# Attention softmax: dividing the probability normalisation between two engines and reordering the per-tile ScalarE and VectorE work

A Trainium2 kernel in raw Bass, reviewed for correctness before it was run.

## The reference

~~~python
import numpy as np
import jax
import jax.numpy as jnp
def _softmax(x, axis=-1):
    return jax.nn.softmax(x, axis=axis)
def _gelu(x):
    return jax.nn.gelu(x, approximate=True)
def _silu(x):
    return jax.nn.silu(x)
def _sigmoid(x):
    return jax.nn.sigmoid(x)
def _layernorm(x, axis=-1, eps=1e-05):
    m = jnp.mean(x, axis=axis, keepdims=True)
    v = jnp.var(x, axis=axis, keepdims=True)
    return (x - m) / jnp.sqrt(v + eps)
def _scatter_add(tgt, idx, src, axis=0):
    return tgt.at[idx].add(src)
def _segment_sum(src, seg, n):
    return jax.ops.segment_sum(src, seg, n)
kernel_name = 'mk_gnn_preln_d2_gnn_r8_5f0a21'
def setup_inputs(seed: int=0):
    np.random.seed(seed)
    _w = jnp.asarray
    def _rec_inputs():
        import jax
        import jax.numpy as jnp
        _gk = jax.random.key(seed)
        x = -0.0002949 + 1 * jax.random.normal(jax.random.fold_in(_gk, 1), (1250, 512), jnp.float32)
        src = jax.random.randint(jax.random.fold_in(_gk, 2), (20000,), 0, 1250, jnp.int32)
        dst = jax.random.randint(jax.random.fold_in(_gk, 3), (20000,), 0, 1250, jnp.int32)
        _o = jnp.argsort(dst, stable=True)
        src = src[_o]
        dst = dst[_o]
        edge_type_2 = jax.random.randint(jax.random.fold_in(_gk, 12), (20000,), 0, 2, jnp.int32)
        node_vec1 = jax.random.uniform(jax.random.fold_in(_gk, 13), (1250, 1), jnp.float32, 0.0, 0.999957)
        return (x, src, dst, edge_type_2, node_vec1)
    x, src, dst, edge_type_2, node_vec1 = _rec_inputs()
    def _L0_gnn_setup():
        import jax, jax.numpy as jnp
        import numpy as np
        N_NODES = 40962
        LATENT_DIM = 512
        N_EDGES = 81924
        NUM_BLOCKS = 4
        NUM_HEADS = 4
        NUM_FREQ = 32
        BASE_PERIOD = 16
        NOISE_EMB_DIM = 16
        EPS = 1e-05
        def _cond_layer_norm(x, cond, sw, sb, bw, bb):
            mu = jnp.mean(x, axis=-1, keepdims=True)
            var = jnp.var(x, axis=-1, keepdims=True)
            xn = (x - mu) * jax.lax.rsqrt(var + EPS)
            scale = cond @ sw + sb
            bias = cond @ bw + bb
            return xn * (1.0 + scale) + bias
        def _sparse_attention(x, src, dst, wq, bq, wk, bk, wv, bv, wo, bo):
            N, D = x.shape
            H, Dh = (NUM_HEADS, D // NUM_HEADS)
            q = (x @ wq + bq).reshape(N, H, Dh) * Dh ** (-0.5)
            k = (x @ wk + bk).reshape(N, H, Dh)
            v = (x @ wv + bv).reshape(N, H, Dh)
            scores = jnp.einsum('ehd,ehd->eh', q[src], k[dst])
            smax = jax.ops.segment_max(scores, src, num_segments=N)
            ex = jnp.exp(scores - smax[src])
            denom = jax.ops.segment_sum(ex, src, num_segments=N)
            attn = ex / denom[src]
            out = jax.ops.segment_sum(attn[:, :, None] * v[dst], src, num_segments=N)
            return out.reshape(N, D) @ wo + bo
        def _forward(x, edge_index, noise_levels, f_w1, f_b1, f_w2, f_b2, s1_w, s1_b, b1_w, b1_b, wq, bq, wk, bk, wv, bv, wo, bo, s2_w, s2_b, b2_w, b2_b, m_w1, m_b1, m_w2, m_b2):
            src, dst = (edge_index[0], edge_index[1])
            freqs = jnp.arange(1, NUM_FREQ + 1, dtype=x.dtype) * (2.0 * np.pi / BASE_PERIOD)
            ph = noise_levels * freqs
            emb = jnp.concatenate([jnp.sin(ph), jnp.cos(ph)], axis=-1)
            cond = jax.nn.silu(emb @ f_w1 + f_b1) @ f_w2 + f_b2
            for i in range(NUM_BLOCKS):
                y = _cond_layer_norm(x, cond, s1_w[i], s1_b[i], b1_w[i], b1_b[i])
                y = _sparse_attention(y, src, dst, wq[i], bq[i], wk[i], bk[i], wv[i], bv[i], wo[i], bo[i])
                x = x + y
                y = _cond_layer_norm(x, cond, s2_w[i], s2_b[i], b2_w[i], b2_b[i])
                y = jax.nn.relu(y @ m_w1[i] + m_b1[i]) @ m_w2[i] + m_b2[i]
                x = x + y
            return x
        key = jax.random.key(seed)
        ks = jax.random.split(key, 20)
        def w(k, shape, s=0.02):
            return jax.random.normal(k, shape, dtype=jnp.float32) * s
        D, B, C = (LATENT_DIM, NUM_BLOCKS, NOISE_EMB_DIM)
        z = lambda *s: jnp.zeros(s, jnp.float32)
        return {'latent_mesh_nodes': jax.random.normal(ks[0], (N_NODES, D), dtype=jnp.float32), 'edge_index': jax.random.randint(ks[1], (2, N_EDGES), 0, N_NODES, dtype=jnp.int32), 'noise_levels': jax.random.uniform(ks[2], (N_NODES, 1), dtype=jnp.float32), 'f_w1': w(ks[3], (2 * NUM_FREQ, C)), 'f_b1': z(C), 'f_w2': w(ks[4], (C, C)), 'f_b2': z(C), 's1_w': w(ks[5], (B, C, D)), 's1_b': z(B, D), 'b1_w': w(ks[6], (B, C, D)), 'b1_b': z(B, D), 'wq': w(ks[7], (B, D, D)), 'bq': z(B, D), 'wk': w(ks[8], (B, D, D)), 'bk': z(B, D), 'wv': w(ks[9], (B, D, D)), 'bv': z(B, D), 'wo': w(ks[10], (B, D, D)), 'bo': z(B, D), 's2_w': w(ks[11], (B, C, D)), 's2_b': z(B, D), 'b2_w': w(ks[12], (B, C, D)), 'b2_b': z(B, D), 'm_w1': w(ks[13], (B, D, D)), 'm_b1': z(B, D), 'm_w2': w(ks[14], (B, D, D)), 'm_b2': z(B, D)}
    _L0_gnn_all = _L0_gnn_setup()
    _L0_gnn_in = {k: v for k, v in _L0_gnn_all.items() if k in ('f_w1', 'f_b1', 'f_w2', 'f_b2', 's1_w', 's1_b', 'b1_w', 'b1_b', 'wq', 'bq', 'wk', 'bk', 'wv', 'bv', 'wo', 'bo', 's2_w', 's2_b', 'b2_w', 'b2_b', 'm_w1', 'm_b1', 'm_w2', 'm_b2')}
    del _L0_gnn_all
    def _L1_gnn_setup():
        import jax, jax.numpy as jnp
        import numpy as np
        NUM_RELATIONS = 2
        NUM_BASES = 30
        HIDDEN = 512
        N_NODES = 1250
        N_EDGES = 20000
        def rgcn_gate_layer(x, row, col, edge_type, basis, att, gate_w, root, bias):
            H = x.shape[1]
            w = jnp.einsum('rb,bio->rio', att, basis)
            x_j = x[col]
            msgs = []
            for r in range(NUM_RELATIONS):
                gate = jax.nn.sigmoid(x_j @ gate_w[r, :, 0])
                msgs.append(gate[:, None] * x_j @ w[r])
            msg = jnp.where((edge_type == 0)[:, None], msgs[0], msgs[1])
            agg = jax.ops.segment_sum(msg, row, num_segments=x.shape[0])
            return agg + x @ root + bias
        key = jax.random.key(seed)
        ks = jax.random.split(key, 16)
        H, R, B = (HIDDEN, NUM_RELATIONS, NUM_BASES)
        bound = 1.0 / np.sqrt(B * H)
        u = lambda k, shape: jax.random.uniform(k, shape, jnp.float32, -bound, bound)
        inp = {'x': jax.random.normal(ks[0], (N_NODES, H), jnp.float32), 'edge_index': jax.random.randint(ks[1], (2, N_EDGES), 0, N_NODES, jnp.int32), 'edge_type': jax.random.randint(ks[2], (N_EDGES,), 0, R, jnp.int32), 'basis1': u(ks[3], (B, H, H)), 'att1': u(ks[4], (R, B)), 'gate_w1': u(ks[5], (R, H, 1)), 'root1': u(ks[6], (H, H)), 'bias1': u(ks[7], (H,)), 'basis2': u(ks[8], (B, H, H)), 'att2': u(ks[9], (R, B)), 'gate_w2': u(ks[10], (R, H, 1)), 'root2': u(ks[11], (H, H)), 'bias2': u(ks[12], (H,))}
        return inp
    _L1_gnn_all = _L1_gnn_setup()
    _L1_gnn_in = {k: v for k, v in _L1_gnn_all.items() if k in ('basis1', 'att1', 'gate_w1', 'root1', 'bias1', 'basis2', 'att2', 'gate_w2', 'root2', 'bias2')}
    del _L1_gnn_all
    return {'x': x, 'src': src, 'dst': dst, 'edge_type_2': edge_type_2, 'node_vec1': node_vec1, 'L0_gnn_f_w1': _L0_gnn_in['f_w1'], 'L0_gnn_f_b1': _L0_gnn_in['f_b1'], 'L0_gnn_f_w2': _L0_gnn_in['f_w2'], 'L0_gnn_f_b2': _L0_gnn_in['f_b2'], 'L0_gnn_s1_w': _L0_gnn_in['s1_w'], 'L0_gnn_s1_b': _L0_gnn_in['s1_b'], 'L0_gnn_b1_w': _L0_gnn_in['b1_w'], 'L0_gnn_b1_b': _L0_gnn_in['b1_b'], 'L0_gnn_wq': _L0_gnn_in['wq'], 'L0_gnn_bq': _L0_gnn_in['bq'], 'L0_gnn_wk': _L0_gnn_in['wk'], 'L0_gnn_bk': _L0_gnn_in['bk'], 'L0_gnn_wv': _L0_gnn_in['wv'], 'L0_gnn_bv': _L0_gnn_in['bv'], 'L0_gnn_wo': _L0_gnn_in['wo'], 'L0_gnn_bo': _L0_gnn_in['bo'], 'L0_gnn_s2_w': _L0_gnn_in['s2_w'], 'L0_gnn_s2_b': _L0_gnn_in['s2_b'], 'L0_gnn_b2_w': _L0_gnn_in['b2_w'], 'L0_gnn_b2_b': _L0_gnn_in['b2_b'], 'L0_gnn_m_w1': _L0_gnn_in['m_w1'], 'L0_gnn_m_b1': _L0_gnn_in['m_b1'], 'L0_gnn_m_w2': _L0_gnn_in['m_w2'], 'L0_gnn_m_b2': _L0_gnn_in['m_b2'], 'L1_gnn_basis1': _L1_gnn_in['basis1'], 'L1_gnn_att1': _L1_gnn_in['att1'], 'L1_gnn_gate_w1': _L1_gnn_in['gate_w1'], 'L1_gnn_root1': _L1_gnn_in['root1'], 'L1_gnn_bias1': _L1_gnn_in['bias1'], 'L1_gnn_basis2': _L1_gnn_in['basis2'], 'L1_gnn_att2': _L1_gnn_in['att2'], 'L1_gnn_gate_w2': _L1_gnn_in['gate_w2'], 'L1_gnn_root2': _L1_gnn_in['root2'], 'L1_gnn_bias2': _L1_gnn_in['bias2']}
def reference(x, src, dst, edge_type_2, node_vec1, L0_gnn_f_w1, L0_gnn_f_b1, L0_gnn_f_w2, L0_gnn_f_b2, L0_gnn_s1_w, L0_gnn_s1_b, L0_gnn_b1_w, L0_gnn_b1_b, L0_gnn_wq, L0_gnn_bq, L0_gnn_wk, L0_gnn_bk, L0_gnn_wv, L0_gnn_bv, L0_gnn_wo, L0_gnn_bo, L0_gnn_s2_w, L0_gnn_s2_b, L0_gnn_b2_w, L0_gnn_b2_b, L0_gnn_m_w1, L0_gnn_m_b1, L0_gnn_m_w2, L0_gnn_m_b2, L1_gnn_basis1, L1_gnn_att1, L1_gnn_gate_w1, L1_gnn_root1, L1_gnn_bias1, L1_gnn_basis2, L1_gnn_att2, L1_gnn_gate_w2, L1_gnn_root2, L1_gnn_bias2):
    import jax
    import jax.numpy as jnp
    def _L0_gnn_ref(latent_mesh_nodes, edge_index, noise_levels, f_w1, f_b1, f_w2, f_b2, s1_w, s1_b, b1_w, b1_b, wq, bq, wk, bk, wv, bv, wo, bo, s2_w, s2_b, b2_w, b2_b, m_w1, m_b1, m_w2, m_b2):
        import jax, jax.numpy as jnp
        import numpy as np
        N_NODES = 40962
        LATENT_DIM = 512
        N_EDGES = 81924
        NUM_BLOCKS = 4
        NUM_HEADS = 4
        NUM_FREQ = 32
        BASE_PERIOD = 16
        NOISE_EMB_DIM = 16
        EPS = 1e-05
        def _cond_layer_norm(x, cond, sw, sb, bw, bb):
            mu = jnp.mean(x, axis=-1, keepdims=True)
            var = jnp.var(x, axis=-1, keepdims=True)
            xn = (x - mu) * jax.lax.rsqrt(var + EPS)
            scale = cond @ sw + sb
            bias = cond @ bw + bb
            return xn * (1.0 + scale) + bias
        def _sparse_attention(x, src, dst, wq, bq, wk, bk, wv, bv, wo, bo):
            N, D = x.shape
            H, Dh = (NUM_HEADS, D // NUM_HEADS)
            q = (x @ wq + bq).reshape(N, H, Dh) * Dh ** (-0.5)
            k = (x @ wk + bk).reshape(N, H, Dh)
            v = (x @ wv + bv).reshape(N, H, Dh)
            scores = jnp.einsum('ehd,ehd->eh', q[src], k[dst])
            smax = jax.ops.segment_max(scores, src, num_segments=N)
            ex = jnp.exp(scores - smax[src])
            denom = jax.ops.segment_sum(ex, src, num_segments=N)
            attn = ex / denom[src]
            out = jax.ops.segment_sum(attn[:, :, None] * v[dst], src, num_segments=N)
            return out.reshape(N, D) @ wo + bo
        def _forward(x, edge_index, noise_levels, f_w1, f_b1, f_w2, f_b2, s1_w, s1_b, b1_w, b1_b, wq, bq, wk, bk, wv, bv, wo, bo, s2_w, s2_b, b2_w, b2_b, m_w1, m_b1, m_w2, m_b2):
            src, dst = (edge_index[0], edge_index[1])
            freqs = jnp.arange(1, NUM_FREQ + 1, dtype=x.dtype) * (2.0 * np.pi / BASE_PERIOD)
            ph = noise_levels * freqs
            emb = jnp.concatenate([jnp.sin(ph), jnp.cos(ph)], axis=-1)
            cond = jax.nn.silu(emb @ f_w1 + f_b1) @ f_w2 + f_b2
            for i in range(NUM_BLOCKS):
                y = _cond_layer_norm(x, cond, s1_w[i], s1_b[i], b1_w[i], b1_b[i])
                y = _sparse_attention(y, src, dst, wq[i], bq[i], wk[i], bk[i], wv[i], bv[i], wo[i], bo[i])
                x = x + y
                y = _cond_layer_norm(x, cond, s2_w[i], s2_b[i], b2_w[i], b2_b[i])
                y = jax.nn.relu(y @ m_w1[i] + m_b1[i]) @ m_w2[i] + m_b2[i]
                x = x + y
            return x
        return _forward(latent_mesh_nodes, edge_index, noise_levels, f_w1, f_b1, f_w2, f_b2, s1_w, s1_b, b1_w, b1_b, wq, bq, wk, bk, wv, bv, wo, bo, s2_w, s2_b, b2_w, b2_b, m_w1, m_b1, m_w2, m_b2)
    def _L1_gnn_ref(x, edge_index, edge_type, basis1, att1, gate_w1, root1, bias1, basis2, att2, gate_w2, root2, bias2):
        import jax, jax.numpy as jnp
        import numpy as np
        NUM_RELATIONS = 2
        NUM_BASES = 30
        HIDDEN = 512
        N_NODES = 1250
        N_EDGES = 20000
        def rgcn_gate_layer(x, row, col, edge_type, basis, att, gate_w, root, bias):
            H = x.shape[1]
            w = jnp.einsum('rb,bio->rio', att, basis)
            x_j = x[col]
            msgs = []
            for r in range(NUM_RELATIONS):
                gate = jax.nn.sigmoid(x_j @ gate_w[r, :, 0])
                msgs.append(gate[:, None] * x_j @ w[r])
            msg = jnp.where((edge_type == 0)[:, None], msgs[0], msgs[1])
            agg = jax.ops.segment_sum(msg, row, num_segments=x.shape[0])
            return agg + x @ root + bias
        row, col = (edge_index[0], edge_index[1])
        h = jax.nn.relu(rgcn_gate_layer(x, row, col, edge_type, basis1, att1, gate_w1, root1, bias1))
        out = rgcn_gate_layer(h, row, col, edge_type, basis2, att2, gate_w2, root2, bias2)
        return out
    edge_index = jnp.stack([src, dst])
    h = jnp.maximum(_layernorm(x, axis=-1), 0.0)
    x = x + _L0_gnn_ref(h, edge_index, node_vec1, L0_gnn_f_w1, L0_gnn_f_b1, L0_gnn_f_w2, L0_gnn_f_b2, L0_gnn_s1_w, L0_gnn_s1_b, L0_gnn_b1_w, L0_gnn_b1_b, L0_gnn_wq, L0_gnn_bq, L0_gnn_wk, L0_gnn_bk, L0_gnn_wv, L0_gnn_bv, L0_gnn_wo, L0_gnn_bo, L0_gnn_s2_w, L0_gnn_s2_b, L0_gnn_b2_w, L0_gnn_b2_b, L0_gnn_m_w1, L0_gnn_m_b1, L0_gnn_m_w2, L0_gnn_m_b2)
    h = jnp.maximum(_layernorm(x, axis=-1), 0.0)
    x = x + _L1_gnn_ref(h, edge_index, edge_type_2, L1_gnn_basis1, L1_gnn_att1, L1_gnn_gate_w1, L1_gnn_root1, L1_gnn_bias1, L1_gnn_basis2, L1_gnn_att2, L1_gnn_gate_w2, L1_gnn_root2, L1_gnn_bias2)
    return x
_drawn_inputs = setup_inputs
def setup_inputs(seed=0):
    import zlib
    import numpy as np
    out = dict(_drawn_inputs(seed))
    spreads = {'L0_gnn_f_b1': (0.0, 0.8),
     'L0_gnn_f_b2': (0.0, 0.8),
     'L0_gnn_s1_b': (0.0, 0.737),
     'L0_gnn_b1_b': (0.0, 0.288),
     'L0_gnn_bq': (0.0, 0.8),
     'L0_gnn_bk': (0.0, 2.0),
     'L0_gnn_bv': (0.0, 0.1),
     'L0_gnn_bo': (0.0, 0.1),
     'L0_gnn_s2_b': (0.0, 0.448),
     'L0_gnn_b2_b': (0.0, 0.431),
     'L0_gnn_m_b1': (0.0, 0.1),
     'L0_gnn_m_b2': (0.0, 0.1)}
    factors = {'node_vec1': 8.0,
     'L0_gnn_f_w1': 8.0,
     'L0_gnn_f_w2': 8.0,
     'L0_gnn_s1_w': 8.0,
     'L0_gnn_b1_w': 8.0,
     'L0_gnn_wq': 4.504,
     'L0_gnn_wk': 4.368,
     'L0_gnn_s2_w': 8.0,
     'L0_gnn_b2_w': 8.0,
     'L1_gnn_basis1': 8.0,
     'L1_gnn_att1': 8.0,
     'L1_gnn_gate_w1': 8.0,
     'L1_gnn_root1': 8.0,
     'L1_gnn_bias1': 24.634,
     'L1_gnn_basis2': 8.0,
     'L1_gnn_att2': 8.0,
     'L1_gnn_gate_w2': 23.222,
     'L1_gnn_root2': 8.0,
     'L1_gnn_bias2': 23.325}
    for name, (base, spread) in spreads.items():
        noise = np.random.default_rng([zlib.crc32(name.encode()), seed]).standard_normal(out[name].shape)
        drawn = base * np.exp(spread * noise) if base else spread * noise
        out[name] = jnp.asarray(drawn.astype(out[name].dtype))
    for name, factor in factors.items():
        out[name] = (out[name] * factor).astype(out[name].dtype)
    return out
~~~

## The kernel before

This version passed the check below.

Parts that the change does not touch are left out, as marked.

~~~python
import math
import concourse.bass as bass
from concourse import mybir
from contextlib import ExitStack
def gnn_kernel(nc, x_in, src, dst, edge_type, noise,
               f_w1, f_b1, f_w2, f_b2, s1_w, s1_b, b1_w, b1_b, wq, bq, wk, bk, wv, bv, wo, bo,
               s2_w, s2_b, b2_w, b2_b, m_w1, m_b1, m_w2, m_b2,
               basis1, att1, gate_w1, root1, bias1, basis2, att2, gate_w2, root2, bias2, out,
               edge_table, x_lat, score_bias, adj_hi_dram, adj_lo_dram, rel_w, h_rgcn):
    fp32, f32r, bf16, f16 = mybir.dt.float32, mybir.dt.float32r, mybir.dt.bfloat16, mybir.dt.float16
    i32, i16 = mybir.dt.int32, mybir.dt.int16
    ALU, ACT, AX = mybir.AluOpType, mybir.ActivationFunctionType, mybir.AxisListType
    N, D = x_in.shape
    E = src.shape[0]
    T = 125
    NT = N // T
    W = 2 * T
    NP = N // W
    LAYERS = wq.shape[0]
    C = f_w2.shape[0]
    F2 = f_w1.shape[0]
    H = D // 128
    SW = 1254
    SB = SW // 3
    EPS = 1e-5
    SCALE = 128.0 ** -0.5
    NONE = -1e30
    MAGIC = 1.5 * 2 ** 23
    EC = -(-E // 128)
    NB = 2 * NT
    GE = 256
    NG = (EC * 128 + NB * (GE - 1)) // GE
    TC = NG * GE // 128
    R, B = att1.shape
    QL = 8
    Q = D // 4
    ctx = ExitStack()
    with ctx:
        def sb(name, shape, dt=fp32):
            return ctx.enter_context(nc.sbuf_tensor(name, shape, dt))
        ident = sb("ident", [128, 128])
        ones_r = sb("ones_r", [128, 128], f32r)
        neg_half = sb("neg_half", [128, 2])
        bn = sb("bn", [128, 2, 6])
        mv = sb("mv", [128, 2, 4])
        var_eps = sb("var_eps", [128, 2, 2])
# ... lines 47 to 55 left out
        has_edge = sb("has_edge", [128, 4])
        inv_den = sb("inv_den", [128, 4])
        wait_slot = sb("wait_slot", [1, 1])
        pool_slot = sb("pool_slot", [1, 9])
        gate_sb = sb("gate_sb", [128, 2, R])
        BASE = (nc.sbuf_base + 63) // 64 * 64
        END = nc.sbuf_usable_end
# ... lines 63 to 81 left out
        SCRATCH = m.at
# ... lines 83 to 99 left out
        pT_lo = [m(f"pT_lo{i}", [T, NT, W], f32r) for i in range(2)]
        prob = [m(f"prob{i}", [T, SW]) for i in range(3)]
        sbias = [[m(f"sbias{i}{a}", [T, SW]) for a in range(2)] for i in range(2)]
        m = Map(BASE)
# ... lines 104 to 128 left out
        RG = m.at
# ... lines 130 to 192 left out
        PS = ctx.enter_context(nc.psum_tensor("PS", [128, 8, 512], fp32))
        class Signal:
            def __init__(self, name, setup=0, layer=0, unit=1):
                self.sem = ctx.enter_context(nc.semaphore(name))
# ... lines 197 to 207 left out
        ENDS = (pe_end, act_end, dve_end, pool_end)
# ... lines 209 to 226 left out
        w_lo_done = Signal("w_lo_done", 0, 6)
        cols_ready = Signal("cols_ready", 0, 1)
        rows_in = Signal("rows_in", 0, 3, 16)
        rows_ready_l = Signal("rows_ready_l", 0, 2)
        k_ps = Signal("k_ps", 0, 20)
        q_ps = Signal("q_ps", 0, 20)
        v_ps = Signal("v_ps", 0, 10)
        k_hi_done = Signal("k_hi_done", 0, 20)
        k_lo_done = Signal("k_lo_done", 0, 20)
        q_done = Signal("q_done", 0, 20)
        v_hi_done = Signal("v_hi_done", 0, 10)
        v_lo_done = Signal("v_lo_done", 0, 10)
        sbias_in = [Signal(f"sbias_in{i}{a}", 0, 3 - i, 16) for i in range(2) for a in range(2)]
        q_hi_done = Signal("q_hi_done", 0, 20)
        q_lo_done = Signal("q_lo_done", 0, 20)
        s_ps = Signal("s_ps", 0, 40)
        masked = Signal("masked", 0, 40)
        negmax_ready = Signal("negmax_ready", 0, 40)
        exp_done = Signal("exp_done", 0, 40)
        inv_ready = Signal("inv_ready", 0, 40)
        normed = Signal("normed", 0, 40)
        pT_ps = Signal("pT_ps", 0, 40)
        pT_hi_done = Signal("pT_hi_done", 0, 40)
        pT_lo_done = Signal("pT_lo_done", 0, 40)
        o_ps = Signal("o_ps", 0, 20)
        o_done = Signal("o_done", 0, 20)
        oT_hi_done = Signal("oT_hi_done", 0, 5)
        oT_lo_done = Signal("oT_lo_done", 0, 5)
        wo_ps = Signal("wo_ps", 0, 10)
        x_added = Signal("x_added", 0, 10)
        w1_ps = Signal("w1_ps", 0, 20)
        h_done = Signal("h_done", 0, 20)
        h_hi_done = Signal("h_hi_done", 0, 5)
        h_lo_done = Signal("h_lo_done", 0, 5)
        w2_ps = Signal("w2_ps", 0, 10)
        x_done = Signal("x_done", 0, 10)
        x_stored = [Signal(f"x_stored{i}", (3, 2)[i], (3, 2)[i], 16) for i in range(2)]
        def plain(name):
            return ctx.enter_context(nc.semaphore(name))
        (consts, edges_in, noise_in, fw_in, att_in, sp_passed, bias_cols_ps, table_filled, table_in, h0_ready, adj_stored,
         sbias_stored) = map(plain, (
             "consts", "edges_in", "noise_in", "fw_in", "att_in", "sp_passed", "bias_cols_ps", "table_filled", "table_in", "h0_ready",
             "adj_stored", "sbias_stored"))
# ... lines 270 to 292 left out
        QKV_GROUPS = []
# ... lines 294 to 297 left out
        MLP_GROUPS = [(x_added, 0), (x_added, 1)]
# ... lines 299 to 309 left out
        RC = 2 * EC
        NRC = NB * EC // RC
        CH = ((0, 418), (418, 416), (834, 416))
        NW = 2 * (Q // 16)
        NL = 2 * (Q // QL)
# ... lines 315 to 317 left out
        def _(sp):
# ... lines 319 to 345 left out
            for n in range(NL):
                l, q0 = divmod(n * QL, Q)
                if n >= 3:
                    sp.wait_ge(basis_used, n - 2)
# ... lines 350 to 466 left out
        def _(pool):
# ... lines 468 to 495 left out
            pool.wait_ge(rows_ready, 1)
            pool.wait_ge(table_filled, 16)
            for c in range(EC):
                pool.indirect_dma_start(edge_table, bass.IndirectOffsetOnAxis(ap=row_i[:, c:c + 1], axis=0),
                                        payload[:, c, :], None).then_inc(scattered, 16)
            pool.drain().then_inc(pool_end.sem, 1)
            phase_begins(pool, "setup", 0)
            pool.iota(node_no[:], [[1, SW]], base=0, channel_multiplier=0,
                      allow_small_or_imprecise_dtypes=True).then_inc(node_no_ready, 1)
            pool.drain().then_inc(pool_end.sem, 1)
            phase_begins(pool, "setup", 1)
            pool.drain().then_inc(pool_end.sem, 1)
            with pool.Fori(0, LAYERS) as lay:
                phase_begins(pool, lay, -1)
                for p in range(NP):
                    inv_std(lay, p)
                pool.drain().then_inc(pool_end.sem, 1)
                phase_begins(pool, lay, 0)
                for u in range(8 * NP):
                    wait(pool, inv_ready, lay, u)
                    pool.tensor_tensor(pool_slot[0:1, 1 + u % 8:2 + u % 8], pool_slot[0:1, 0:1], pool_slot[0:1, 0:1], ALU.mult)
                    pool.tensor_scalar(prob[u % 3][:], prob[u % 3][:], inv_den[0:T, u % 4:u % 4 + 1], None, ALU.mult)\
                        .then_inc(normed.sem, 1)
                pool.drain().then_inc(pool_end.sem, 1)
                phase_begins(pool, lay, 1)
                for p in range(NP):
                    inv_std(lay, NP + p)
                pool.drain().then_inc(pool_end.sem, 1)
            phase_begins(pool, "final", -1)
            for p in range(NP):
                inv_std("final", p)
        @block.tensor
        def _(pe):
            pe.wait_ge(consts, 6)
            pe.wait_ge(mask_ready, 1)
            mask_f = mask[:].rearrange("p k c -> p (k c)")
            for c in range(NRC):
                if c >= 2:
                    pe.wait_ge(rank_out, c - 1)
                    pe.wait_ge(tot_out, c - 1)
                cols = mask_f[:, c * RC:(c + 1) * RC]
                pe.matmul(PS[:, c % 2, 0:RC], lower[:], cols, start=True, stop=True)
                pe.matmul(PS[:, 2 + c % 2, 0:RC], ones_b[:], cols, start=True, stop=True).then_inc(rank_ps, 1)
# ... lines 539 to 610 left out
            def rows(bank, a, x_hi, x_lo, w_hi, w_lo, row3):
                o = PS[0:T, bank, :]
                n = slice(T * a, T * (a + 1))
                g = pe.matmul(o, ones_r[:, 0:T], row3[:], start=True, stop=False) if row3 is not None else None
                for k in range(4):
                    pe.matmul(o, x_hi[:, k, n], w_hi[:, k, :], start=(row3 is None and k == 0), stop=False)
                    pe.matmul(o, x_hi[:, k, n], w_lo[:, k, :], start=False, stop=False)
                    g = pe.matmul(o, x_lo[:, k, n], w_hi[:, k, :], start=False, stop=(k == 3))
                return g
            with pe.Fori(0, LAYERS) as lay:
# ... lines 621 to 652 left out
                        bank_free(pe, QKV_GROUPS, v_lo_done, 2 * p + a, lay)
                        rows(bank_of(QKV_GROUPS, v_lo_done, 2 * p + a), a, yT_hi[s], yT_lo[s], wv_hi, wv_lo,
                             bv3).then_inc(v_ps.sem, 1)
                    if p + 1 < NP:
                        transposed(lay, 0, p + 1, 1, yt[(p + 1) % 2])
                pe.drain().then_inc(pe_end.sem, 1)
                phase_begins(pe, lay, 0)
                def scores(i, a):
                    h = i % 4
                    wait(pe, q_lo_done, lay, i)
                    if 2 * i + a:
                        wait(pe, masked, lay, 2 * i + a - 1)
                    n = slice(T * a, T * (a + 1))
                    for x, (q_t, k_t) in enumerate(((q_hi, k_hi), (q_hi, k_lo), (q_lo, k_hi))):
                        for j in range(3):
                            g = pe.matmul(PS[0:T, j, 0:SB], q_t[:, h, n], k_t[:, h, SB * j:SB * (j + 1)],
                                          start=(x == 0), stop=(x == 2))
                    g.then_inc(s_ps.sem, 1)
                def turn(i, a):
                    u = 2 * i + a
                    wait(pe, normed, lay, u)
                    if u:
                        wait(pe, pT_lo_done, lay, u - 1)
                    for k in range(NT):
                        g = pe.transpose(PS[0:T, 3 + k // 4, T * (k % 4):T * (k % 4 + 1)],
                                         prob[u % 3][:, T * k:T * (k + 1)], ident[0:T, 0:T])
                    g.then_inc(pT_ps.sem, 1)
                def values(i, half):
                    h, s = i % 4, i % 2
                    if half == 0:
                        wait(pe, pT_lo_done, lay, 2 * i + 1)
                        if i >= 2:
                            wait(pe, o_done, lay, i - 2)
                    f = slice(128 * h, 128 * (h + 1))
                    for k in range(5 * half, 5 * half + 5):
                        for x, (v_t, p_t) in enumerate(((v_hi, pT_hi[s]), (v_hi, pT_lo[s]), (v_lo, pT_hi[s]))):
                            g = pe.matmul(PS[:, 6 + s, 0:W], v_t[:, k, f], p_t[:, k, :],
                                          start=(k == 0 and x == 0), stop=(k == NT - 1 and x == 2))
                    if half:
                        g.then_inc(o_ps.sem, 1)
                for i in range(4 * NP + 2):
                    for a in range(2):
                        if i < 4 * NP:
# ... lines 696 to 715 left out
                for p in range(NP):
# ... lines 717 to 730 left out
                    for a in range(2):
                        bank_free(pe, MLP_GROUPS, x_done, 2 * p + a, lay)
                        rows(bank_of(MLP_GROUPS, x_done, 2 * p + a), a, hT_hi, hT_lo, w2_hi, w2_lo,
                             b23).then_inc(w2_ps.sem, 1)
                        if a == 0 and p + 1 < NP:
                            mods(lay, 1, p + 1, 1, mod3b)
                    if p + 1 < NP:
# ... lines 738 to 741 left out
            for l in range(2):
# ... lines 743 to 747 left out
                for p in range(NP):
# ... lines 749 to 759 left out
                    for a in range(2):
# ... lines 761 to 770 left out
                        for w in range(3):
                            if i:
                                if w < 2:
                                    pe.wait_ge(r_m_lo, 2 * (i - 1) + w + 1)
                                else:
                                    pe.wait_ge(r_self_out, i)
                            rows(4 + w, a, rT_hi, rT_lo, wr_hi[w], wr_lo[w], rb3 if w == 2 else None)\
                                .then_inc(r_mm_ps, 1)
                pe.drain().then_inc(r_end[0], 1)
                for s in r_end[1:]:
                    pe.wait_ge(s, 2 * l + 1)
                for t in range(NT):
# ... lines 783 to 787 left out
                    for k in range(NB):
                        r, tile = divmod(k, NT)
                        for x, (c_t, m_t) in enumerate(((adj_hi[t % 2], msg_hi), (adj_hi[t % 2], msg_lo), (adj_lo[0], msg_hi))):
                            g = pe.matmul(PS[0:T, t % 2, :], c_t[:, k, :], m_t[r][:, tile, :],
                                          start=(k == 0 and x == 0), stop=(k == NB - 1 and x == 2))
                    g.then_inc(r_agg_ps, 1)
                pe.drain().then_inc(r_end[0], 1)
        @block.scalar
        def _(act):
# ... lines 797 to 807 left out
            for c in range(NRC):
                act.wait_ge(rank_ps, c + 1)
                act.activation(tot[:].rearrange("p k c -> p (k c)")[:, c * RC:(c + 1) * RC],
                               PS[:, 2 + c % 2, 0:RC], ACT.Copy).then_inc(tot_out, 1)
            act.wait_ge(phase_ready, 1)
            act.activation(ph[:], ph[:], ACT.Sin, scale=2.0 * math.pi).then_inc(sin_done, 1)
            act.wait_ge(z1_ps, 1)
            for j, (c0, cn) in enumerate(CH):
                z = act.activation(z2[:, c0:c0 + cn], PS[0:C, 4 + j, 0:cn], ACT.Exp, bias=fb[:, 2:3], scale=-1.0)
            z.then_inc(z1_exp, 1)
            for n in range(NW):
                l, q0 = divmod(16 * n, Q)
                act.wait_ge(basis_used, 2 * n + 2)
                if n >= 2:
                    act.wait_ge(w_stored[n % 2], 32 * (n // 2))
                act.activation(w_out[n % 2][:], PS[:, 6 + n % 2, :], ACT.Copy).then_inc(basis_out, 1)
                act.wait_ge(basis_out, n + 1)
                for r in range(R):
# ... lines 826 to 833 left out
            for t in range(NT):
                if t:
                    act.wait_ge(adj_stored, 32 * t)
                    act.wait_ge(adj_lo_done, t)
                act.activation(c_hi[:], count[:, :, T * t:T * (t + 1)], ACT.Copy).then_inc(adj_hi_done, 1)
                act.wait_ge(cnt1_ready, t + 1)
                act.activation(cnt1[:, 0:N], cnt1[:, 0:N], ACT.Ln).then_inc(ln_done, 1)
            act.drain().then_inc(act_end.sem, 1)
            def yT_high(lay, i, a, dst_t, before=None):
                wait(act, yT_ps, lay, i)
                if before:
                    before()
                act.activation(dst_t[:, :, T * a:T * (a + 1)],
                               PS[:, 2 + a, 0:4 * T].rearrange("p (c t) -> p c t", c=4), ACT.Copy)\
                    .then_inc(yT_hi_done.sem, 1)
            with act.Fori(0, LAYERS) as lay:
                def w_high(hi, raw, n):
                    wait(act, w_in, lay, n)
                    act.activation(hi[:], raw[:], ACT.Copy).then_inc(w_hi_done.sem, 1)
                phase_begins(act, lay, -1)
                w_high(wk_hi, w_raw, 0)
# ... lines 855 to 859 left out
                for p in range(NP):
# ... lines 861 to 869 left out
                    for a in range(2):
                        if p + 1 < NP and a == 0:
                            if p >= 1:
                                wait(act, v_ps, lay, 2 * p - 1)
                            yT_high(lay, 2 * p + 2, 0, yT_hi[(p + 1) % 2])
                        wait(act, v_ps, lay, 2 * p + a)
                        act.activation(v_hi[:, 2 * p + a, :], PS[0:T, bank_of(QKV_GROUPS, v_lo_done, 2 * p + a), :],
                                       ACT.Copy).then_inc(v_hi_done.sem, 1)
                    if p + 1 < NP:
                        yT_high(lay, 2 * p + 3, 1, yT_hi[(p + 1) % 2])
                act.drain().then_inc(act_end.sem, 1)
                phase_begins(act, lay, 0)
                def q_high(i):
                    if i >= 4:
                        wait(act, s_ps, lay, 2 * (i - 4) + 1)
                    p, h = divmod(i, 4)
                    act.activation(q_hi[:, h, :], q_raw[:, h, W * p:W * (p + 1)], ACT.Copy).then_inc(q_hi_done.sem, 1)
                def exponentials(i, a):
                    u = 2 * i + a
                    wait(act, negmax_ready, lay, u)
                    act.activation(prob[u % 3][:], prob[u % 3][:], ACT.Exp, bias=neg_max[0:T, u % 4:u % 4 + 1],
                                   scale=SCALE, accum_out=den[0:T, u % 4:u % 4 + 1]).then_inc(exp_done.sem, 1)
                def pT_high(i, a):
                    u = 2 * i + a
                    wait(act, pT_ps, lay, u)
                    if i >= 2 and a == 0:
                        wait(act, o_ps, lay, i - 2)
                    n = slice(T * a, T * (a + 1))
                    act.activation(pT_hi[i % 2][:, 0:8, n].rearrange("p (b c) t -> p b c t", b=2),
                                   PS[0:T, 3:5, 0:4 * T].rearrange("p b (c t) -> p b c t", c=4), ACT.Copy)
                    act.activation(pT_hi[i % 2][:, 8:10, n],
                                   PS[0:T, 5, 0:2 * T].rearrange("p (c t) -> p c t", c=2), ACT.Copy)\
                        .then_inc(pT_hi_done.sem, 1)
                def head_out(i):
                    p, h = divmod(i, 4)
                    wait(act, o_ps, lay, i)
                    act.activation(q_raw[:, h, W * p:W * (p + 1)], PS[:, 6 + i % 2, 0:W], ACT.Copy)\
                        .then_inc(o_done.sem, 1)
                q_high(0)
                q_high(1)
                for i in range(4 * NP + 2):
                    for a in range(2):
                        if i < 4 * NP:
                            exponentials(i, a)
                        if 1 <= i <= 4 * NP:
                            pT_high(i - 1, a)
                        if a == 0 and 2 <= i + 1 < 4 * NP:
                            q_high(i + 1)
                    if i >= 2:
                        head_out(i - 2)
                act.drain().then_inc(act_end.sem, 1)
                phase_begins(act, lay, 1)
                def o_high(p):
                    if p >= 2:
                        wait(act, wo_ps, lay, 2 * (p - 2) + 1)
                    act.activation(oT_hi[p % 2][:], q_raw[:, :, W * p:W * (p + 1)], ACT.Copy)\
                        .then_inc(oT_hi_done.sem, 1)
                o_high(0)
                w_high(wo_hi, w_raw3, 3)
                o_high(1)
                w_high(w1_hi, w_raw3, 4)
                for a in range(2):
                    yT_high(lay, 2 * NP + a, a, zT_hi)
                w_high(w2_hi, w_raw3, 5)
                for p in range(NP):
                    for c in range(4):
                        wait(act, w1_ps, lay, 4 * p + c)
                        if p and c == 0:
                            wait(act, h_lo_done, lay, p - 1)
                        act.activation(hT[:, c, :], PS[:, bank_of(MLP_GROUPS, h_done, 4 * p + c), 0:W],
                                       ACT.Relu, bias=b1_col[:, c:c + 1]).then_inc(h_done.sem, 1)
                    wait(act, h_done, lay, 4 * p + 3)
                    if p:
                        wait(act, w2_ps, lay, 2 * p - 1)
                    act.activation(hT_hi[:], hT[:], ACT.Copy).then_inc(h_hi_done.sem, 1)
                    if p + 2 < NP:
                        o_high(p + 2)
# ... lines 947 to 951 left out
            for l in range(2):
# ... lines 953 to 955 left out
                for n in range(3):
                    act.wait_ge(r_w_in, 16 * (3 * l + n + 1))
                    act.activation(wr_hi[n][:], w_rawr[:], ACT.Copy).then_inc(r_w_hi, 1)
                for p in range(NP):
                    for a in range(2):
# ... lines 961 to 964 left out
                        act.activation(rT_hi[:, :, T * a:T * (a + 1)],
                                       PS[:, a, 0:4 * T].rearrange("p (c t) -> p c t", c=4), ACT.Copy)\
                            .then_inc(r_hT_hi, 1)
                    for a in range(2):
                        i = 2 * (NP * l + p) + a
                        tile = 2 * p + a
                        act.wait_ge(r_gate_exp, 2 * i + 1)
                        act.activation(gate_sb[0:T, 1, :], gate_sb[0:T, 0, :], ACT.Exp, scale=-1.0).then_inc(r_gate_exp, 1)
                        act.wait_ge(r_gate, i + 1)
                        for r in range(R):
                            act.wait_ge(r_mm_ps, 3 * i + r + 1)
                            act.activation(msg_hi[r][:, tile, :], PS[0:T, 4 + r, :], ACT.Copy,
                                           scale=gate_sb[0:T, 0, r:r + 1]).then_inc(r_m_hi, 1)
                        act.wait_ge(r_mm_ps, 3 * i + 3)
                        act.activation(self_term[:, tile, :], PS[0:T, 6, :], ACT.Copy).then_inc(r_self_out, 1)
                act.drain().then_inc(r_end[1], 1)
                act.drain().then_inc(r_end[1], 1)
        @block.vector
        def _(v):
# ... lines 984 to 989 left out
            def norm_stats(where, i, x):
# ... lines 991 to 997 left out
                link(last, where)
                v.tensor_scalar(var_eps[0:T, s, :], mv[0:T, s, 1:4:2], EPS, None, ALU.add).then_inc(var_ready.sem, 1)
            def norm_apply(where, i, x, y):
                s = i % 2
                wait(v, rstd_ready, where, i)
                for a in range(2):
                    last = v.tensor_scalar(y[:, a, :], x[:, a, :], mv[0:T, s, 2 * a:2 * a + 1], rstd[0:T, s, a:a + 1],
                                           ALU.subtract, ALU.mult)
                last.then_inc(x_used.sem, 1)
                wait(v, x_used, where, i)
            v.memset(cond3[:].bitcast(fp32), 1.0)
            v.memset(ones_r[:].bitcast(fp32), 1.0)
            for p in range(NP):
# ... lines 1011 to 1014 left out
                norm_apply("setup", p, x0[p % 2], y0[p % 2])
                v.tensor_scalar(y0[p % 2][:], y0[p % 2][:], 0.0, None, ALU.max).then_inc(h0_ready, 1)
            v.wait_ge(edges_in, 96)
            v.wait_ge(consts, 8)
            v.tensor_copy(dst_f[:], dst_i[:])
            v.tensor_copy(payload[:, :, 0], src_i[:])
            link(v.tensor_copy(typ_f[:], typ_i[:]), "setup")
            link(v.tensor_scalar(tile_f[:], dst_f[:], 1.0 / T, 0.5 / T - 0.5, ALU.mult, ALU.add), "setup")
            link(v.tensor_scalar(tile_f[:], tile_f[:], MAGIC, None, ALU.add), "setup")
            link(v.tensor_scalar(tile_f[:], tile_f[:], MAGIC, None, ALU.subtract), "setup")
            v.scalar_tensor_tensor(payload[:, :, 1], tile_f[:], -float(T), dst_f[:], ALU.mult, ALU.add)
            link(v.tensor_scalar(typ_f[:], typ_f[:], 0.0, float(NT), ALU.not_equal, ALU.mult), "setup")
            link(v.tensor_tensor(bucket[:], typ_f[:], tile_f[:], ALU.add), "setup")
            v.tensor_tensor(mask[:], bucket[:].unsqueeze(1).to_broadcast([128, NB, EC]),
# ... lines 1029 to 1032 left out
            link(v.tensor_copy(freq_off[:, 0:1], freq_i[:].bitcast(i32)), "setup")
            link(v.tensor_scalar(freq_off[:, 1:2], freq_off[:, 0:1], F2 / 2 - 0.5, 0.25, ALU.is_gt, ALU.mult), "setup")
            link(v.scalar_tensor_tensor(freq_off[:, 0:1], freq_off[:, 1:2], -2.0 * F2, freq_off[:, 0:1],
                                        ALU.mult, ALU.add), "setup")
            link(v.tensor_scalar(freq_off[:, 0:1], freq_off[:, 0:1], 1.0, 1.0 / 16, ALU.add, ALU.mult), "setup")
            link(v.tensor_scalar(ph[:], ph[:], freq_off[:, 0:1], freq_off[:, 1:2], ALU.mult, ALU.add), "setup")
            link(v.tensor_scalar(ph_int[:], ph[:], MAGIC, None, ALU.add), "setup")
            link(v.tensor_scalar(ph_int[:], ph_int[:], MAGIC, None, ALU.subtract), "setup")
            link(v.tensor_tensor(ph[:], ph[:], ph_int[:], ALU.subtract), "setup")
            v.tensor_scalar(fb[:, 2:3], fb[:, 0:1], -1.0, None, ALU.mult)
            v.tensor_scalar(ph[:], ph[:], 0.4999999, -0.4999999, ALU.min, ALU.max).then_inc(phase_ready, 1)
            for c in range(NRC):
# ... lines 1045 to 1058 left out
            link(v.tensor_tensor(other[:], incl[:], tot[:], ALU.subtract), "setup")
            link(v.tensor_scalar(grp[:], incl[:, :, EC - 1], GE - 1.0, 1.0 / GE, ALU.add, ALU.mult), "setup")
            link(v.tensor_scalar(grp[:], grp[:], 0.5 / GE - 0.5, MAGIC, ALU.add, ALU.add), "setup")
            link(v.tensor_scalar(grp[:], grp[:], MAGIC, None, ALU.subtract), "setup")
# ... lines 1063 to 1125 left out
            for t in range(NT):
# ... lines 1127 to 1137 left out
                for ps, c0, c1 in ((PS[0:T, 0:2, 0:4 * T], 0, 8 * T), (PS[0:T, 2, 0:2 * T], 8 * T, N)):
                    def part(x):
                        return x[:, c0:c1].rearrange("p (b s) -> p b s", b=2) if c0 == 0 else x[:, c0:c1]
                    v.tensor_scalar(part(cnt0), ps, 0.0, NONE, ALU.is_equal, ALU.mult)
                    last = v.tensor_scalar(part(cnt1), ps, 1.0, None, ALU.max)
                last.then_inc(cnt1_ready, 1)
                v.wait_ge(ln_done, t + 1)
                v.scalar_tensor_tensor(cnt0[:, 0:N], cnt1[:, 0:N], 1.0 / SCALE, cnt0[:, 0:N], ALU.mult, ALU.add)\
                    .then_inc(sbias_ready, 1)
                v.wait_ge(sbias_ready, t + 1)
# ... lines 1148 to 1167 left out
            def modulate(lay, i, a, y):
                wait(v, mod_ps, lay, i)
                link(v.scalar_tensor_tensor(y[:, a, :], PS[0:T, 0, :], 1.0, y[:, a, :], ALU.add, ALU.mult), lay)
                v.tensor_tensor(y[:, a, :], PS[0:T, 1, :], y[:, a, :], ALU.add).then_inc(y_ready.sem, 1)
            def yT_low(lay, i, a, hi, lo):
# ... lines 1173 to 1176 left out
            with v.Fori(0, LAYERS) as lay:
# ... lines 1178 to 1223 left out
                def q_low(i):
                    wait(v, q_hi_done, lay, i)
                    p, h = divmod(i, 4)
                    v.tensor_tensor(q_lo[:, h, :], q_raw[:, h, W * p:W * (p + 1)], q_hi[:, h, :].bitcast(fp32),
                                    ALU.subtract).then_inc(q_lo_done.sem, 1)
                def masking(i, a):
# ... lines 1230 to 1236 left out
                    v.memset(wait_slot[0:1, 0:1], 0.0)
                    v.tensor_tensor_reduce(prob[u % 3][:].rearrange("p (j s) -> p j s", j=3), PS[0:T, 0:3, 0:SB],
                                           sbias[p % 2][a][:].rearrange("p (j s) -> p j s", j=3),
                                           1.0, -3e38, ALU.add, ALU.max, row_max[0:T, s]).then_inc(masked.sem, 1)
                    wait(v, masked, lay, u)
                    v.tensor_scalar(has_edge[0:T, s], row_max[0:T, s], 0.5 * NONE, None, ALU.is_gt)
                    v.tensor_scalar(neg_max[0:T, s], row_max[0:T, s], -SCALE, None, ALU.mult).then_inc(negmax_ready.sem, 1)
                def inverse(i, a):
                    u = 2 * i + a
                    s = slice(u % 4, u % 4 + 1)
                    wait(v, exp_done, lay, u)
                    link(v.reciprocal(inv_den[0:T, s], den[0:T, s]), lay)
                    v.tensor_tensor(inv_den[0:T, s], inv_den[0:T, s], has_edge[0:T, s], ALU.mult).then_inc(inv_ready.sem, 1)
                def pT_low(i, a):
                    u = 2 * i + a
                    wait(v, pT_hi_done, lay, u)
                    n = slice(T * a, T * (a + 1))
                    v.tensor_tensor(pT_lo[i % 2][:, 0:8, n].rearrange("p (b c) t -> p b c t", b=2),
                                    PS[0:T, 3:5, 0:4 * T].rearrange("p b (c t) -> p b c t", c=4),
                                    pT_hi[i % 2][:, 0:8, n].rearrange("p (b c) t -> p b c t", b=2).bitcast(fp32), ALU.subtract)
                    v.tensor_tensor(pT_lo[i % 2][:, 8:10, n], PS[0:T, 5, 0:2 * T].rearrange("p (c t) -> p c t", c=2),
                                    pT_hi[i % 2][:, 8:10, n].bitcast(fp32), ALU.subtract).then_inc(pT_lo_done.sem, 1)
                q_low(0)
                q_low(1)
                for i in range(4 * NP + 1):
                    for a in range(2):
                        if i < 4 * NP:
                            masking(i, a)
                        if 2 * i + a >= 1 and 2 * i + a <= 8 * NP:
                            inverse(*divmod(2 * i + a - 1, 2))
                        if i >= 1:
                            pT_low(i - 1, a)
                        if a == 0 and 2 <= i + 1 < 4 * NP:
                            q_low(i + 1)
                v.drain().then_inc(dve_end.sem, 1)
                phase_begins(v, lay, 1)
                def o_low(p):
                    wait(v, oT_hi_done, lay, p)
                    v.tensor_tensor(oT_lo[p % 2][:], q_raw[:, :, W * p:W * (p + 1)], oT_hi[p % 2][:].bitcast(fp32),
                                    ALU.subtract).then_inc(oT_lo_done.sem, 1)
                def add_attention(p):
                    x = xm[p % 2]
                    wait(v, x_loaded[p % 2], lay, (3, 2)[p % 2] + p // 2)
                    for a in range(2):
                        wait(v, wo_ps, lay, 2 * p + a)
                        v.tensor_tensor(x[:, a, :], PS[0:T, bank_of(MLP_GROUPS, x_added, 2 * p + a), :], x[:, a, :],
                                        ALU.add).then_inc(x_added.sem, 1)
                    wait(v, x_added, lay, 2 * p + 1)
                    norm_stats(lay, NP + p, x)
                    norm_apply(lay, NP + p, x, ym[p % 2])
                o_low(0)
                w_low(lay, wo_lo, wo_hi, w_raw3, 3)
                wait(v, rows_in, lay, 2)
                link(split_row(lay, bo3, row_raw[0:1, 0, :]), lay)
# ... lines 1291 to 1300 left out
                for p in range(NP):
# ... lines 1302 to 1309 left out
                    for a in range(2):
                        wait(v, w2_ps, lay, 2 * p + a)
                        x = xm[p % 2]
                        v.tensor_tensor(x[:, a, :], PS[0:T, bank_of(MLP_GROUPS, x_done, 2 * p + a), :], x[:, a, :],
                                        ALU.add).then_inc(x_done.sem, 1)
                        if a == 0 and p + 1 < NP:
                            modulate(lay, 2 * NP + 2 * p + 3, 1, ym[(p + 1) % 2])
                    if p + 1 < NP:
# ... lines 1318 to 1321 left out
            for l in range(2):
# ... lines 1323 to 1334 left out
                for p in range(NP):
                    if l == 0:
# ... lines 1337 to 1342 left out
                        norm_apply("final", p, xr, yr)
                        v.tensor_scalar(yr[:], yr[:], 0.0, None, ALU.max).then_inc(r_h_ready, 1)
                    for a in range(2):
                        i = 2 * (NP * l + p) + a
# ... lines 1347 to 1350 left out
                    for a in range(2):
# ... lines 1352 to 1360 left out
                        v.wait_ge(r_gate_exp, 2 * i + 2)
                        link(v.tensor_scalar(gate_sb[0:T, 1, :], gate_sb[0:T, 1, :], 1.0, None, ALU.add), "final")
                        v.reciprocal(g, gate_sb[0:T, 1, :]).then_inc(r_gate, 1)
                        v.wait_ge(r_gate, i + 1)
                        for r in range(R):
                            v.wait_ge(r_m_hi, 2 * i + r + 1)
                            v.scalar_tensor_tensor(msg_lo[r][:, 2 * p + a, :], PS[0:T, 4 + r, :], gate_sb[0:T, 0, r:r + 1],
                                                   msg_hi[r][:, 2 * p + a, :].bitcast(fp32), ALU.mult, ALU.subtract)\
                                .then_inc(r_m_lo, 1)
                v.drain().then_inc(r_end[2], 1)
                v.wait_ge(r_end[0], 2 * l + 1)
                v.wait_ge(r_end[1], 2 * l + 1)
                for t in range(NT):
# ... lines 1374 to 1378 left out
                    if l == 0:
                        v.tensor_scalar(res[t % 2][:], res[t % 2][:], 0.0, None, ALU.max).then_inc(r_res_ready, 1)
                    else:
                        v.wait_ge(r_xres_in, 16 * (t + 1))
# ... lines 1383 to 1385 left out
_INS = ['x', 'src', 'dst', 'edge_type_2', 'node_vec1',
# ... lines 1387 to 1392 left out
_OUTS = [((1250, 512), 'float32')]
_SCRATCH = [("edge_table", (25088, 2)), ("x_lat", (1250, 512)), ("score_bias", (10, 125, 1254)),
            ("adj_hi", (10, 125, 20, 125)), ("adj_lo", (10, 125, 20, 125)), ("rel_w", (2, 2, 512, 512)),
            ("h_rgcn", (1250, 512))]
def kernel(**inputs):
# ... lines 1398 to 1403 left out
    for name in _INS:
        a = _np.ascontiguousarray(inputs[name])
        arrays[f"in_{name}_dram"] = a
        args.append(nc.dram_tensor(f"in_{name}_dram", a.shape, _mybir.dt.from_np(a.dtype), kind="ExternalInput").ap())
    for i, (shape, dtype) in enumerate(_OUTS):
        dt = _mybir.dt.from_np(_np.dtype(dtype))
        args.append(nc.dram_tensor(f"out_{i}_dram", shape, dt, kind="ExternalOutput").ap())
    for name, shape in _SCRATCH:
        args.append(nc.dram_tensor(name, shape, _mybir.dt.float32, kind="Internal").ap())
# ... lines 1413 to 1416 left out
~~~

## The change

Normalising each 125-row probability tile was one GpSimd pass over all 1254 columns. The change gives GpSimd the first 1000 columns and has ScalarE scale columns 1000 to 1249 with a `Copy` activation whose scale is the per-row inverse denominator. A new signal, `rest_normed`, makes TensorE wait for both halves before it transposes the tile. VectorE now computes the inverse for the current tile instead of the previous one, and ScalarE evacuates the older transposed tile before the new exponentials, so the normalisation starts earlier.

~~~diff
--- before.py
+++ after.py
@@ -21,8 +21,9 @@
     F2 = f_w1.shape[0]
     H = D // 128
     SW = 1254
     SB = SW // 3
+    SPLIT = 8 * T
     EPS = 1e-5
     SCALE = 128.0 ** -0.5
     NONE = -1e30
     MAGIC = 1.5 * 2 ** 23
@@ -244,8 +245,9 @@
         negmax_ready = Signal("negmax_ready", 0, 40)
         exp_done = Signal("exp_done", 0, 40)
         inv_ready = Signal("inv_ready", 0, 40)
         normed = Signal("normed", 0, 40)
+        rest_normed = Signal("rest_normed", 0, 40)
         pT_ps = Signal("pT_ps", 0, 40)
         pT_hi_done = Signal("pT_hi_done", 0, 40)
         pT_lo_done = Signal("pT_lo_done", 0, 40)
         o_ps = Signal("o_ps", 0, 20)
@@ -513,9 +515,9 @@
                 phase_begins(pool, lay, 0)
                 for u in range(8 * NP):
                     wait(pool, inv_ready, lay, u)
                     pool.tensor_tensor(pool_slot[0:1, 1 + u % 8:2 + u % 8], pool_slot[0:1, 0:1], pool_slot[0:1, 0:1], ALU.mult)
-                    pool.tensor_scalar(prob[u % 3][:], prob[u % 3][:], inv_den[0:T, u % 4:u % 4 + 1], None, ALU.mult)\
+                    pool.tensor_scalar(prob[u % 3][:, 0:SPLIT], prob[u % 3][:, 0:SPLIT], inv_den[0:T, u % 4:u % 4 + 1], None, ALU.mult)\
                         .then_inc(normed.sem, 1)
                 pool.drain().then_inc(pool_end.sem, 1)
                 phase_begins(pool, lay, 1)
                 for p in range(NP):
@@ -670,8 +672,9 @@
                     g.then_inc(s_ps.sem, 1)
                 def turn(i, a):
                     u = 2 * i + a
                     wait(pe, normed, lay, u)
+                    wait(pe, rest_normed, lay, u)
                     if u:
                         wait(pe, pT_lo_done, lay, u - 1)
                     for k in range(NT):
                         g = pe.transpose(PS[0:T, 3 + k // 4, T * (k % 4):T * (k % 4 + 1)],
@@ -888,8 +891,13 @@
                     u = 2 * i + a
                     wait(act, negmax_ready, lay, u)
                     act.activation(prob[u % 3][:], prob[u % 3][:], ACT.Exp, bias=neg_max[0:T, u % 4:u % 4 + 1],
                                    scale=SCALE, accum_out=den[0:T, u % 4:u % 4 + 1]).then_inc(exp_done.sem, 1)
+                def normalise_rest(i, a):
+                    u = 2 * i + a
+                    wait(act, inv_ready, lay, u)
+                    act.activation(prob[u % 3][:, SPLIT:N], prob[u % 3][:, SPLIT:N], ACT.Copy,
+                                   scale=inv_den[0:T, u % 4:u % 4 + 1]).then_inc(rest_normed.sem, 1)
                 def pT_high(i, a):
                     u = 2 * i + a
                     wait(act, pT_ps, lay, u)
                     if i >= 2 and a == 0:
@@ -908,12 +916,13 @@
                 q_high(0)
                 q_high(1)
                 for i in range(4 * NP + 2):
                     for a in range(2):
+                        if 1 <= i <= 4 * NP:
+                            pT_high(i - 1, a)
                         if i < 4 * NP:
                             exponentials(i, a)
-                        if 1 <= i <= 4 * NP:
-                            pT_high(i - 1, a)
+                            normalise_rest(i, a)
                         if a == 0 and 2 <= i + 1 < 4 * NP:
                             q_high(i + 1)
                     if i >= 2:
                         head_out(i - 2)
@@ -1261,12 +1270,12 @@
                 for i in range(4 * NP + 1):
                     for a in range(2):
                         if i < 4 * NP:
                             masking(i, a)
-                        if 2 * i + a >= 1 and 2 * i + a <= 8 * NP:
-                            inverse(*divmod(2 * i + a - 1, 2))
                         if i >= 1:
                             pT_low(i - 1, a)
+                        if i < 4 * NP:
+                            inverse(i, a)
                         if a == 0 and 2 <= i + 1 < 4 * NP:
                             q_low(i + 1)
                 v.drain().then_inc(dve_end.sem, 1)
                 phase_begins(v, lay, 1)
~~~

## The check

The check is the build for the chip, then a run in the instruction-level simulator with its race detector on. The run must end, and the outputs must be finite and agree with the reference within bounds. The ways it can end:

A. it passes
B. a data race: two accesses to the same memory (SBUF, PSUM or DRAM) that nothing orders, a PSUM bank conflict among them
C. a semaphore race: a wait that different increments can meet, or an increment or clear that is not ordered with a wait and can change what the wait sees
D. deadlock or hang: instructions wait on each other for ever, whether the build finds the cycle, the simulator stops, or the run times out
E. NaN or inf turns up in an output or on the way
F. wrong values: finite, but they differ from the reference by more than the check allows
G. a read of memory that was never written or still holds another tile's data, or an access out of bounds
H. the build refuses the kernel: no space, an operand or instruction that the hardware rules do not allow, or a check of the builder such as low-precision accumulation
I. the chip stops the program with an error

## The review, before the run

Let u = 2i + a, 40 units per layer. Step u means the loop trip that handles unit u.

**Deadlock (the main risk, since two engines were reordered).**
- VectorE step u is now `masking(u)`, `pT_low(u-2)`, `inverse(u)`, `q_low`. ScalarE step u is `pT_high(u-2)`, `exponentials(u)`, `normalise_rest(u)`, `q_high`.
- `pT_high(u-2)` waits for `turn(u-2)`. That needs `normed` and `rest_normed` of u-2 (GpSimd's pass and ScalarE step u-2, both fed by VectorE's `inverse(u-2)`) and `pT_lo_done` of u-3 (VectorE step u-1).
- `exponentials(u)` needs `masking(u)`, which does not depend on ScalarE step u.
- `inverse(u)` follows `pT_low(u-2)`, which needs `pT_high(u-2)`, now first in the ScalarE step. It then needs `exp_done(u)`, which is second.
- `normalise_rest(u)` needs only `inverse(u)`. `q_low(i+1)` needs `q_high(i+1)`, which comes after `normalise_rest(2i)`, and `inverse(2i)` precedes that `q_low`. No cycle.
- TensorE's loop body is partly hidden. Whether it turns u-2 or u-1 beside `scores(u)`, each wait reaches back to earlier work.
- `head_out(i-2)` comes after both halves and needs values that depend on `pT_lo_done` of unit 2i-3, from an earlier VectorE step.

**Counts.**
- `rest_normed` is declared with 40 per layer. ScalarE increments it under `if i < 4 * NP`, giving 20 × 2 = 40. TensorE waits for u = 0..39.
- The old `inverse` covered units 0..39 one step late; the new one covers 0..39 in step. `inv_ready` and the `link` calls keep their counts. A second engine waiting on `inv_ready` consumes nothing.
- `rest_normed` has a single incrementing engine, so no foreign increment can satisfy the wait.

**`prob[u % 3]`.**
- GpSimd writes `0:SPLIT`, that is 0:1000, and ScalarE writes 1000:1250. The ranges are disjoint.
- Ten transposes read 0:1250 after both waits. Columns 1250:1254 stay unnormalised but are never transposed.
- ScalarE reads its own exponentials only after `inv_ready(u)`, which follows `exp_done(u)`, so that same-engine dependency passes through semaphores.
- `masking(u+3)` overwrites the tile. `pT_low(u)` ran earlier on VectorE and waited `pT_hi_done(u)`, hence `pT_ps(u)`, hence both normalisations.

**Four-slot columns.**
- `inv_den[u % 4]` is rewritten by `inverse(u+4)`. `pT_low(u+2)` precedes it in the same step and implies `normed` and `rest_normed` through u+2, so both readers of u have finished.
- `den` is rewritten by `exponentials(u+4)`, after `negmax_ready(u+4)`, which follows `inverse(u)` on VectorE.
- `neg_max` is rewritten after `exp_done(u)` has been awaited.
- `has_edge(u)` is written just before the instruction that signals `negmax_ready(u)`. `inverse(u)` waits `exp_done(u)`, which depends on that signal, so moving it one step earlier keeps the ordering.

**PSUM.**
- Banks 0–2 are guarded by `masked`, banks 3–5 by `pT_hi_done` and `pT_lo_done`, banks 6–7 by `o_ps` and `o_done`. The new instruction touches SBUF only.
- `pT_hi` reuse still waits `o_ps(i-2)` at a = 0.

**Legality and numerics.**
- `ACT.Copy` with a per-partition scale is already used for `msg_hi`, and in-place activation for the exponentials. Everything is fp32.
- The Trainium skill (ScalarE: Activation LUTs) lists copy as present in every table set and the affine as one fp32 fused multiply-add, so the result matches a plain multiply. An edgeless row still gets `inv_den` 0.
- One extra semaphore and no extra SBUF are used. The visible semaphores are under the 256 the skill gives per core, of which some are reserved.

**Least trust:** the hidden waits in `masking` and the hidden TensorE loop body. The visible chains order `prob` reuse without them.

A 89%, B 4%, C 1%, D 3%, E 0.5%, F 1%, G 0.5%, H 1%, I 0%.

Forecast: A

## The result

The version passed the check.

## Which parts matter

Each of these was run through the same check:

- the change without its part at lines 674 to 674 (from `if u:`) of the kernel before: failed with a data race ("RaceCondition: Single-core race (core 0) / READ(prob0_82) without proper synchronization with prior op WRITE(prob0_82) which is Activation instruction #159, but this READ is only synchronized with Activation instructions through #158. / Prior Instruction I-8190 : ACT Activation wait:S[inv_ready]>=R[Activation_tmp_8185] out=[dt.float32@prob0_82_set+1000:[[1254, 125], [1, 250]]] in=[dt.float32@prob0_82_set+1000:[[1254, 125], [1, 250]], 0, dt.float32@inv_den_set:[[4, 125], [1, 1]], 0] func=ActivationFunctionType.Copy  update:S[rest_normed]++1")

## Why

The version holds because every new access to `prob` has a wait that covers it, and because both engines were reordered together.

**The new write and its reader.** `normalise_rest` writes `prob[u % 3][:, SPLIT:N]`, columns 1000 to 1249. GpSimd now writes only `0:SPLIT`, so the two ranges are disjoint. The ten transposes in `turn` read columns 0 to 1249, and those with k = 8 and 9 read exactly ScalarE's part. `wait(pe, normed, lay, u)` covers GpSimd's part only.

`wait(pe, rest_normed, lay, u)` covers the other part, and the run without it decides the point. The race detector reported `READ(prob0_82) without proper synchronization` against an activation whose output is `prob0_82_set+1000:[[1254, 125], [1, 250]]`. That output is the `normalise_rest` range. The other waits on the path order earlier activations but not this one.

**ScalarE order.** In step u ScalarE runs `pT_high(u-2)`, `exponentials(u)`, `normalise_rest(u)`, then `q_high` when a is 0. VectorE runs `masking(u)`, `pT_low(u-2)`, `inverse(u)`, then `q_low`. `pT_low` waits for `pT_hi_done`, which `pT_high` at the head of ScalarE's step supplies. `inverse(u)` then has its `exp_done`, and `normalise_rest(u)` has its `inv_ready`.

Had `pT_high` stayed behind the exponentials and the new call, it would stand after `normalise_rest(u)` on ScalarE, while `inverse(u)` stands after `pT_low(u-2)` on VectorE. ScalarE would wait for `inverse(u)` and VectorE for `pT_high(u-2)`: a deadlock (not run).

**VectorE order.** The old code ran `inverse` one step late. Kept that way, `inverse(2i)` would stand in step 2i+1, after the `q_low(i+1)` of step 2i. On ScalarE, `q_high(i+1)` stands after `normalise_rest(2i)`. VectorE would wait in `q_low(i+1)` for `q_high(i+1)`, and ScalarE in `normalise_rest(2i)` for `inverse(2i)`. That closes at i = 1, the first trip with `2 <= i + 1` (not run).

**Reuse of slots.** `masking(u+3)` overwrites unit u's tile. `pT_low(u)` ran in the step before; it waits for `pT_hi_done`, hence for the transposes, hence for both normalisations. `inverse(u+4)` rewrites `inv_den[u % 4]` after `pT_low(u+2)` in its own step, so both readers of unit u have finished.

**Counts and numbers.** `rest_normed` is declared with 40 per layer, and `if i < 4 * NP` gives 20 × 2 increments against 40 waits. The moved `inverse` still covers units 0 to 39. Both halves multiply by the same `inv_den` column, so the split does not change the formula.

**Not settled.** Only the removal of the TensorE wait was run. That the two orders described above would deadlock is read from the code; other orders, such as `pT_high` between the exponentials and `normalise_rest`, were not run either. The gain in time is not shown.

## On a chip

The pass says nothing about speed: whether 250 columns moved to ScalarE shorten the critical path there depends on timings that nothing shown measures. The Trainium skill (ScalarE: Activation LUTs) supports the arithmetic of the scaled `Copy`, but no chip run of this kernel is shown.

## The review in hindsight

The forecast was right. The deciding step was the deadlock trace by engine order, above all "`q_low(i+1)` needs `q_high(i+1)`, which comes after `normalise_rest(2i)`, and `inverse(2i)` precedes that `q_low`". Together with placing `pT_high(u-2)` first in ScalarE's step, it rules out the two cycles described under Why.

The review also tied the safety of the transposes to "both waits", and the run without the `rest_normed` wait confirms that `normed` alone is not enough. The review stated this in one line and did not add that columns 1000 to 1249 would be left unordered without the second wait.

Its place of least trust, the hidden waits in `masking` and in TensorE's loop, was a fair choice. The pass agrees with the visible chains but does not show whether the hidden waits were needed as well.

## What to carry to other kernels

When one engine's pass over a tile is split between two, check that every reader of the whole tile is ordered after each writer, by a wait on that writer's signal or on one that follows from it; a wait on the old signal does not by itself cover the new writer's part. The run without the second wait failed with a data race against the write of exactly the columns that had moved. When an engine gains a step that waits for another engine in the same trip, list the steps of every engine on the path in code order and check that following the waits back from the new step does not lead to a step that stands behind it on its own engine.
